# A change to a kernel

A Trainium2 kernel in raw Bass for eight cores. Each change is traced through the code before it is run; then its result is given, and at the end why.

## The inputs

From the reference program:

~~~python
kernel_name = 'mk_recurrent_d1_jaxref_r8_26de62'
~~~

The reference program's inputs, by name, type and shape, before any split over the cores:

~~~text
L0_attn_hidden_states: float32 [2, 1024, 512]
L0_attn_up_w: float32 [128, 512]
L0_attn_gate_w: float32 [128, 512]
L0_attn_local_point: float32 [128]
L0_attn_local_approx_output: float32 [512, 128]
L0_attn_fuse_weight: float32 [512, 128, 6]
L0_attn_discount_factor: float32 [6]
L0_attn_ffn_gate_w: float32 [1248, 512]
L0_attn_ffn_up_w: float32 [1248, 512]
L0_attn_ffn_down_w: float32 [512, 1248]
L0_ffn_gate_t: int32 [1792, 512]
L0_ffn_up_t: int32 [1792, 512]
L0_ffn_down_t: int32 [512, 1792]
L0_ffn_gate_s: float32 [1792]
L0_ffn_up_s: float32 [1792]
L0_ffn_down_s: float32 [512]
~~~

## The kernel

This version passes the check below.

~~~python
import math
from contextlib import ExitStack
import concourse.bass as bass
from concourse import mybir
P = 128
F32 = mybir.dt.float32
F32R = mybir.dt.float32r
F16 = mybir.dt.float16
I32 = mybir.dt.int32
ALU = mybir.AluOpType
ACT = mybir.ActivationFunctionType
CORES = 8
ALL_ROWS = 2048
ROWS = ALL_ROWS // CORES
RT = ROWS // P
H = 512
KT = H // P
S = 128
G = 6
FA, FB = 1792, 1248
JA = FA // P
JB = (FB + P - 1) // P
CW = KT * P
CHUNK = 3 * CW
GATE, UP, DOWN = PARTS = tuple(slice(i * CW, (i + 1) * CW) for i in range(3))
ORDER = "BBABABAABAABABAABAABAAAB"
UNITS = len(ORDER)
NTH = [ORDER[:u].count(ORDER[u]) for u in range(UNITS)]
UNIT_A = [u for u in range(UNITS) if ORDER[u] == "A"]
UNIT_B = [u for u in range(UNITS) if ORDER[u] == "B"]
assert len(UNIT_A) == JA and len(UNIT_B) == JB
RAW = 6
INTS = 4
WD = 4
WB = 4
HB = 3
WARM = 20
SPLIT = 2
TERM_AFTER = {u: n // 2 for n, u in enumerate(UNIT_A) if n % 2 == 0}
FUSE_AFTER = {u: n // 2 for n, u in enumerate(UNIT_A) if n % 2 == 1}
XS = 2.0 ** 11
HALF = H // 2
EPS = 1e-5
KEEP = 2.5
RESULTS = ((0, slice(0, H)), (1, slice(0, HALF)), (1, slice(HALF, H)))
GSC, USC, LP, DISC = 0, JA, 2 * JA, 2 * JA + 1
VEC = 2 * JA + 1 + G
def build(nc, x, wA, wB, wlocal, wfuse, vec, dscale, out):
    with ExitStack() as ctx:
        def sb(name, shape, dt):
            return ctx.enter_context(nc.sbuf_tensor(name, shape, dt))
        def psum(name):
            return ctx.enter_context(nc.psum_tensor(name, [P, 512], F32))
        def sem(name):
            return ctx.enter_context(nc.semaphore(name))
        xrow = sb("xrow", [P, RT, H], F32)
        xn = sb("xn", [P, RT, H], F32)
        res = xn
        xhi = sb("xhi", [P, KT, ROWS], F32R)
        xlo = sb("xlo", [P, KT, ROWS], F32R)
        xhi16 = sb("xhi16", [P, KT, ROWS], F16)
        xlo16 = sb("xlo16", [P, KT, ROWS], F16)
        bn = sb("bn", [P, RT, 6], F32)
        mv = sb("mv", [P, RT, 2], F32)
        negm = sb("negm", [P, 1], F32)
        rstd = sb("rstd", [P, RT], F32)
        eps = sb("eps", [P, 1], F32)
        unused = sb("unused", [P, 2], F32)
        ident = sb("ident", [P, P], F32)
        idle = sb("idle", [P, ROWS], F16)
        raw = sb("raw", [P, RAW, CHUNK], F32)
        wint = sb("wint", [P, INTS, 2 * CW], F16)
        wdown = sb("wdown", [P, WD, CW], F32R)
        whi = sb("whi", [P, WB, CHUNK], F32R)
        wlo = sb("wlo", [P, WB, CHUNK], F32R)
        lraw = sb("lraw", [P, 2 * CW], F32)
        lhi = sb("lhi", [P, 2 * CW], F32R)
        llo = sb("llo", [P, 2 * CW], F32R)
        fraw = sb("fraw", [P, G + 1, H], F32)
        fhi = sb("fhi", [P, G + 1, H], F32R)
        flo = sb("flo", [P, G + 1, H], F32R)
        vecs = sb("vecs", [P, VEC], F32)
        em = sb("em", [P, G], F32)
        euler = sb("euler", [P, G], F32)
        minus = sb("minus", [P, G], F32)
        dsb = sb("dsb", [P, H], F32)
        sg = sb("sg", [P, 2, ROWS], F32)
        h32 = sb("h32", [P, 2, ROWS], F32)
        hhi = sb("hhi", [P, HB, ROWS], F32R)
        hlo = sb("hlo", [P, HB, ROWS], F32R)
        up = sb("up", [P, 2, ROWS], F32)
        delta = sb("delta", [P, ROWS], F32)
        near = sb("near", [P, ROWS], F32)
        thi = sb("thi", [P, G + 1, ROWS], F32R)
        tlo = sb("tlo", [P, G + 1, ROWS], F32R)
        g = lraw[:, :].rearrange("p (i h) -> p i h", i=RT)
        late = sb("late", [P, HALF], F32)
        pair = [(psum(f"gate{i}"), psum(f"up{i}")) for i in range(2)]
        acc_a = [psum(f"acc_a{i}") for i in range(RT)]
        acc_b = [psum(f"acc_b{i}") for i in range(RT)]
        last_bank = pair[1][0]
        s_x = [sem(f"s_x{i}") for i in range(RT)]
        s_vec = sem("s_vec")
        s_ds = sem("s_ds")
        s_local = [sem(f"s_local{i}") for i in range(2)]
        s_fuse = [sem(f"s_fuse{m}") for m in range(G + 1)]
        s_part = [[sem(f"s_part{u}_{p}") for p in range(3)] for u in range(SPLIT)]
        s_raw = [sem(f"s_raw{i}") for i in range(RAW)]
        s_out = [sem(f"s_out{i}") for i in range(RT + 1)]
        s_eps = sem("s_eps")
        s_idle = sem("s_idle")
        s_xhi16 = sem("s_xhi16")
        s_xlo16 = sem("s_xlo16")
        s_scales = sem("s_scales")
        s_zero = sem("s_zero")
        s_id = sem("s_id")
        s_bn = sem("s_bn")
        s_ag = sem("s_ag")
        s_sd = sem("s_sd")
        s_neg = sem("s_neg")
        s_rs = sem("s_rs")
        s_xn = [sem(f"s_xn{i}") for i in range(RT)]
        s_T = sem("s_T")
        s_xhi = sem("s_xhi")
        s_xlo = sem("s_xlo")
        s_lhi = sem("s_lhi")
        s_llo = sem("s_llo")
        s_em = sem("s_em")
        s_pow = sem("s_pow")
        s_fhi = sem("s_fhi")
        s_flo = sem("s_flo")
        s_int = sem("s_int")
        s_wdown = sem("s_wdown")
        s_whi = sem("s_whi")
        s_wlo = sem("s_wlo")
        s_gate = sem("s_gate")
        s_up = sem("s_up")
        s_silu = sem("s_silu")
        s_free = sem("s_free")
        s_hhi = sem("s_hhi")
        s_hlo = sem("s_hlo")
        s_down = sem("s_down")
        s_dve = sem("s_dve")
        s_term = sem("s_term")
        s_ascaled = sem("s_ascaled")
        s_g = sem("s_g")
        s_s = sem("s_s")
        s_res = sem("s_res")
        block = ctx.enter_context(nc.Block())
        def banks(u):
            return pair[(u + 1) % 2]
        def landed(u, part):
            if u < SPLIT:
                return s_part[u][part], 16
            return s_raw[u % RAW], 16 * (u // RAW + (u % RAW >= SPLIT))
        def turned(i):
            return acc_b[i][:, :].rearrange("p (k r) -> p k r", k=KT)
        @block.sync
        def _(sp):
            def source(u):
                n = NTH[u]
                return (wA if ORDER[u] == "A" else wB)[:, n * CHUNK:(n + 1) * CHUNK]
            def target(u):
                to = raw[:, u % RAW, :]
                return to.bitcast(I32) if ORDER[u] == "A" else to
            for i in range(RT):
                sp.dma_start(xrow[:, i, :], x[i * P:(i + 1) * P, :]).then_inc(s_x[i], 16)
            for n in range(2):
                part = slice((1 - n) * CW, (2 - n) * CW)
                sp.dma_start(lraw[:, part], wlocal[:, part]).then_inc(s_local[n], 16)
            for u in range(SPLIT):
                for p, part in enumerate(PARTS):
                    sp.dma_start(target(u)[:, part], source(u)[:, part]).then_inc(s_part[u][p], 16)
            for u in range(SPLIT, UNITS):
                before = u - RAW
                if before >= 0:
                    if ORDER[before] == "A":
                        sp.wait_ge(s_int, NTH[before] + 1)
                        sp.wait_ge(s_wdown, NTH[before] + 1)
                    else:
                        sp.wait_ge(s_wlo, 3 * NTH[before] + 3)
                sp.dma_start(target(u), source(u)).then_inc(s_raw[u % RAW], 16)
                if u in FUSE_AFTER:
                    m = FUSE_AFTER[u]
                    sp.dma_start(fraw[:, m, :], wfuse[:, m * H:(m + 1) * H]).then_inc(s_fuse[m], 16)
            sp.dma_start(dsb[:, :], dscale).then_inc(s_ds, 16)
            for n, (i, cols) in enumerate(RESULTS):
                sp.wait_ge(s_res, n + 1)
                sp.dma_start(out[i * P:(i + 1) * P, cols], res[:, i, cols]).then_inc(s_out[n], 16)
            for n in range(len(RESULTS)):
                sp.wait_ge(s_out[n], 16)
        @block.gpsimd
        def _(pool):
            pool.memset(ident[:, :], 0.0).then_inc(s_zero, 1)
            pool.wait_ge(s_zero, 1)
            pool.affine_select(out=ident[:, :], in_=ident[:, :], compare_op=ALU.not_equal, fill=1.0, base=0,
                               pattern=[[-1, P]], channel_multiplier=1).then_inc(s_id, 1)
            pool.memset(euler[:, :], math.e).then_inc(s_pow, 1)
            pool.wait_ge(s_neg, 1)
            pool.wait_ge(s_rs, 1)
            pool.tensor_scalar(xn[:, 0, :], xrow[:, 0, :], negm[:, 0:1], rstd[:, 0:1], ALU.add, ALU.mult)\
                .then_inc(s_xn[0], 1)
            for n in range(2):
                part = slice((1 - n) * CW, (2 - n) * CW)
                pool.wait_ge(s_local[n], 16)
                pool.tensor_scalar(lhi[:, part], lraw[:, part], 1.0, 1.0, ALU.mult, ALU.mult).then_inc(s_lhi, 1)
            pool.wait_ge(s_vec, 16)
            pool.tensor_scalar(minus[:, :], vecs[:, DISC:DISC + G], -1.0, 1.0, ALU.mult, ALU.mult).then_inc(s_pow, 1)
            pool.wait_ge(s_pow, 2)
            pool.tensor_tensor(minus[:, 1:G], minus[:, 1:G], vecs[:, DISC:DISC + G - 1], ALU.add).then_inc(s_pow, 1)
            pool.wait_ge(s_pow, 3)
            pool.tensor_tensor(em[:, :], euler[:, :], minus[:, :], ALU.pow).then_inc(s_em, 1)
        @block.scalar
        def _(act):
            def integers_down(u):
                a = NTH[u]
                act.wait_ge(*landed(u, 2))
                if a >= WD:
                    act.wait_ge(s_down, UNIT_A[a - WD] + 1)
                act.activation(wdown[:, a % WD, :], raw[:, u % RAW, DOWN].bitcast(I32), ACT.Copy).then_inc(s_wdown, 1)
            def weights_high(u, p):
                b = NTH[u]
                act.wait_ge(*landed(u, p))
                if b >= WB and p == 0:
                    act.wait_ge(s_down, UNIT_B[b - WB] + 1)
                act.activation(whi[:, b % WB, PARTS[p]], raw[:, u % RAW, PARTS[p]], ACT.Copy).then_inc(s_whi, 1)
            def fuse_high(m):
                act.wait_ge(s_fuse[m], 16)
                act.activation(fhi[:, m, :], fraw[:, m, :], ACT.Copy).then_inc(s_fhi, 1)
            act.dma_start(vecs[:, :], vec).then_inc(s_vec, 16)
            act.wait_ge(s_eps, 1)
            act.activation(unused[:, 0:1], eps[:, :], ACT.Sqrt)
            for i in range(RT):
                act.wait_ge(s_ag, i + 1)
                act.activation(rstd[:, i:i + 1], mv[:, i, 1:2], ACT.Sqrt, bias=eps[:, 0:1]).then_inc(s_sd, 1)
                if i == 0:
                    act.activation(negm[:, :], mv[:, 0, 0:1], ACT.Copy, scale=-1.0).then_inc(s_neg, 1)
            for i in range(RT):
                act.wait_ge(s_T, i + 1)
                act.activation(xhi[:, :, i * P:(i + 1) * P], turned(i), ACT.Copy).then_inc(s_xhi, 1)
            act.activation(unused[:, 1:2], eps[:, :], ACT.Silu)
            weights_high(0, 0)
            weights_high(0, 1)
            for i in range(RT):
                act.wait_ge(s_xlo, i + 1)
                act.activation(xhi16[:, :, i * P:(i + 1) * P], turned(i), ACT.Copy, scale=XS).then_inc(s_xhi16, 1)
            weights_high(0, 2)
            for p in range(3):
                weights_high(1, p)
            act.wait_ge(s_scales, 2)
            for u in range(UNITS):
                coming = ORDER[u + 2] if u + 2 < UNITS else None
                act.wait_ge(s_gate, u + 2)
                act.activation(sg[:, u % 2, :], banks(u)[0][:, 0:ROWS], ACT.Silu,
                               scale=vecs[:, GSC + NTH[u]:GSC + NTH[u] + 1] if ORDER[u] == "A" else 1.0).then_inc(s_silu, 1)
                if coming == "B":
                    weights_high(u + 2, 0)
                act.wait_ge(s_free, u + 2)
                if u >= HB:
                    act.wait_ge(s_down, u - HB + 1)
                act.activation(hhi[:, u % HB, :], h32[:, u % 2, :], ACT.Copy).then_inc(s_hhi, 1)
                if coming == "A":
                    integers_down(u + 2)
                if coming == "B":
                    weights_high(u + 2, 1)
                    weights_high(u + 2, 2)
                if u in FUSE_AFTER:
                    fuse_high(FUSE_AFTER[u])
            for i in range(RT):
                act.wait_ge(s_ascaled, i + 1)
                act.activation(g[:, i, :], g[:, i, :], ACT.Silu).then_inc(s_g, 1)
        @block.vector
        def _(dve):
            steps = [0]
            def link(ins):
                steps[0] += 1
                ins.then_inc(s_dve, 1)
                dve.wait_ge(s_dve, steps[0])
            def stats(i):
                dve.wait_ge(s_x[i], 16)
                dve.bn_stats(bn[:, i, :], xrow[:, i, :]).then_inc(s_bn, 1)
            def aggregate(i):
                dve.wait_ge(s_bn, i + 1)
                dve.bn_aggr(mv[:, i, :], bn[:, i, :]).then_inc(s_ag, 1)
            def inverse(i):
                dve.wait_ge(s_sd, i + 1)
                dve.reciprocal(rstd[:, i:i + 1], rstd[:, i:i + 1]).then_inc(s_rs, 1)
            def local_low(n):
                part = slice((1 - n) * CW, (2 - n) * CW)
                dve.wait_ge(s_lhi, n + 1)
                dve.tensor_tensor(llo[:, part], lraw[:, part], lhi[:, part].bitcast(F32), ALU.subtract).then_inc(s_llo, 1)
            def weights_low(u, p):
                b, part = NTH[u], PARTS[p]
                if b >= WB and p == 0:
                    dve.wait_ge(s_down, UNIT_B[b - WB] + 1)
                dve.wait_ge(s_whi, 3 * b + p + 1)
                dve.tensor_tensor(wlo[:, b % WB, part], raw[:, u % RAW, part], whi[:, b % WB, part].bitcast(F32),
                                  ALU.subtract).then_inc(s_wlo, 1)
            def integers(u):
                a = NTH[u]
                dve.wait_ge(*landed(u, 1))
                if a >= INTS:
                    dve.wait_ge(s_up, UNIT_A[a - INTS] + 2)
                dve.tensor_scalar(wint[:, a % INTS, :], raw[:, u % RAW, 0:2 * CW].bitcast(I32), 1.0, None, ALU.mult)\
                    .then_inc(s_int, 1)
            def fuse_low(m):
                dve.wait_ge(s_fhi, m + 1)
                dve.tensor_tensor(flo[:, m, :], fraw[:, m, :], fhi[:, m, :].bitcast(F32), ALU.subtract).then_inc(s_flo, 1)
            def local_out():
                distance, projection = banks(-1)
                dve.wait_ge(s_gate, 1)
                dve.tensor_scalar(delta[:, :], distance[:, 0:ROWS], vecs[:, LP:LP + 1], None, ALU.subtract).then_inc(s_dve, 1)
                dve.wait_ge(s_up, 1)
                dve.tensor_scalar(up[:, 0, :], projection[:, 0:ROWS], 1.0, None, ALU.mult).then_inc(s_free, 1)
                steps[0] += 1
                dve.wait_ge(s_dve, steps[0])
                link(dve.scalar_tensor_tensor(out=near[:, :], in0=delta[:, :], scalar=KEEP, in1=delta[:, :],
                                              op0=ALU.is_le, op1=ALU.mult))
                link(dve.scalar_tensor_tensor(out=near[:, :], in0=delta[:, :], scalar=-KEEP, in1=near[:, :],
                                              op0=ALU.is_ge, op1=ALU.mult))
                dve.wait_ge(s_free, 1)
            def term(m):
                old, new = up[:, (m + 1) % 2, :], up[:, m % 2, :]
                if m:
                    if m == 1:
                        dve.wait_ge(s_em, 1)
                    link(dve.scalar_tensor_tensor(out=new, in0=old, scalar=em[:, m - 1:m], in1=(near if m == 5 else delta)[:, :],
                                                  op0=ALU.mult, op1=ALU.mult))
                link(dve.tensor_scalar(thi[:, m, :], new, 1.0, None, ALU.mult))
                dve.tensor_tensor(tlo[:, m, :], new, thi[:, m, :].bitcast(F32), ALU.subtract).then_inc(s_term, 1)
            dve.memset(idle[:, :], 0.0).then_inc(s_idle, 1)
            dve.memset(eps[:, :], EPS).then_inc(s_eps, 1)
            stats(0)
            aggregate(0)
            stats(1)
            inverse(0)
            aggregate(1)
            inverse(1)
            dve.wait_ge(s_rs, 2)
            dve.tensor_scalar(xn[:, 1, :], xrow[:, 1, :], mv[:, 1, 0:1], rstd[:, 1:2], ALU.subtract, ALU.mult)\
                .then_inc(s_xn[1], 1)
            for i in range(RT):
                rows = slice(i * P, (i + 1) * P)
                dve.wait_ge(s_xhi, i + 1)
                dve.tensor_tensor(xlo[:, :, rows], turned(i), xhi[:, :, rows].bitcast(F32), ALU.subtract).then_inc(s_xlo, 1)
            local_low(0)
            local_low(1)
            weights_low(0, 0)
            weights_low(0, 1)
            dve.wait_ge(s_vec, 16)
            for scales in (slice(GSC, GSC + JA), slice(USC, USC + JA)):
                dve.tensor_scalar(vecs[:, scales], vecs[:, scales], 1.0 / XS, None, ALU.mult).then_inc(s_scales, 1)
            local_out()
            for i in range(RT):
                rows = slice(i * P, (i + 1) * P)
                dve.wait_ge(s_xhi16, i + 1)
                dve.scalar_tensor_tensor(out=xlo16[:, :, rows], in0=turned(i), scalar=XS, in1=xhi16[:, :, rows],
                                         op0=ALU.mult, op1=ALU.subtract).then_inc(s_xlo16, 1)
            weights_low(0, 2)
            for p in range(3):
                weights_low(1, p)
            dve.wait_ge(s_scales, 2)
            for u in range(UNITS):
                coming = ORDER[u + 2] if u + 2 < UNITS else None
                dve.wait_ge(s_up, u + 2)
                dve.wait_ge(s_silu, u + 1)
                dve.scalar_tensor_tensor(out=h32[:, u % 2, :], in0=banks(u)[1][:, 0:ROWS],
                                         scalar=vecs[:, USC + NTH[u]:USC + NTH[u] + 1] if ORDER[u] == "A" else 1.0,
                                         in1=sg[:, u % 2, :], op0=ALU.mult, op1=ALU.mult).then_inc(s_free, 1)
                if coming == "A":
                    integers(u + 2)
                if coming == "B":
                    weights_low(u + 2, 0)
                dve.wait_ge(s_hhi, u + 1)
                dve.tensor_tensor(hlo[:, u % HB, :], h32[:, u % 2, :], hhi[:, u % HB, :].bitcast(F32), ALU.subtract)\
                    .then_inc(s_hlo, 1)
                if coming == "B":
                    weights_low(u + 2, 1)
                    weights_low(u + 2, 2)
                if u in TERM_AFTER:
                    term(TERM_AFTER[u])
                if u in FUSE_AFTER:
                    fuse_low(FUSE_AFTER[u])
            dve.wait_ge(s_ds, 16)
            dve.wait_ge(s_down, UNIT_A[-1] + 1)
            for i in range(RT):
                dve.tensor_tensor(g[:, i, :], acc_a[i][:, :], dsb[:, :], ALU.mult).then_inc(s_ascaled, 1)
            def scaled(dst, part, i, cols):
                link(dve.tensor_tensor(dst, part, g[:, i, cols], ALU.mult))
            dve.wait_ge(s_g, RT)
            for n, (i, cols) in enumerate(RESULTS):
                if n < 2:
                    dve.wait_ge(s_s, n + 1)
                scaled(res[:, i, cols], acc_b[i][:, cols], i, cols)
                whole = dve.tensor_tensor(res[:, i, cols], res[:, i, cols], xrow[:, i, cols], ALU.add)
                if n < 2:
                    whole.then_inc(s_res, 1)
                else:
                    link(whole)
                    dve.wait_ge(s_s, n + 1)
                    scaled(late[:, :], last_bank[:, 0:HALF], i, cols)
                    dve.tensor_tensor(res[:, i, cols], res[:, i, cols], late[:, :], ALU.add).then_inc(s_res, 1)
        @block.tensor
        def _(pe):
            def keep_warm(n):
                for _ in range(n):
                    pe.matmul(pair[1][0][:, 0:ROWS], idle[:, 0:P], idle[:, :], start=True, stop=True)
            def times(bank, w, rows, first=False, final=False):
                for k in range(KT):
                    ins = pe.matmul(bank[:, 0:ROWS], w[:, k * P:(k + 1) * P], rows[:, k, :],
                                    start=(first and k == 0), stop=(final and k == KT - 1))
                return ins
            def local():
                distance, projection = banks(-1)
                far, near_by = slice(CW, 2 * CW), slice(0, CW)
                pe.wait_ge(s_xhi, RT)
                pe.wait_ge(s_lhi, 1)
                times(distance, lhi[:, far], xhi, first=True)
                pe.wait_ge(s_lhi, 2)
                times(projection, lhi[:, near_by], xhi, first=True)
                pe.wait_ge(s_llo, 1)
                times(distance, llo[:, far], xhi)
                pe.wait_ge(s_xlo, RT)
                times(distance, lhi[:, far], xlo, final=True).then_inc(s_gate, 1)
                times(projection, lhi[:, near_by], xlo)
                pe.wait_ge(s_llo, 2)
                times(projection, llo[:, near_by], xhi, final=True).then_inc(s_up, 1)
            def gate_up(u):
                n = NTH[u]
                if u >= 1:
                    pe.wait_ge(s_free, u)
                gate, up_bank = banks(u)
                if ORDER[u] == "A":
                    w = wint[:, n % INTS, :]
                    pe.wait_ge(s_int, n + 1)
                    if n == 0:
                        pe.wait_ge(s_xlo16, RT)
                    times(gate, w[:, GATE], xhi16, first=True)
                    times(gate, w[:, GATE], xlo16, final=True).then_inc(s_gate, 1)
                    times(up_bank, w[:, UP], xhi16, first=True)
                    times(up_bank, w[:, UP], xlo16, final=True).then_inc(s_up, 1)
                else:
                    hi, lo = whi[:, n % WB, :], wlo[:, n % WB, :]
                    pe.wait_ge(s_wlo, 3 * n + 1)
                    times(gate, hi[:, GATE], xhi, first=True)
                    times(gate, hi[:, GATE], xlo)
                    times(gate, lo[:, GATE], xhi, final=True).then_inc(s_gate, 1)
                    pe.wait_ge(s_wlo, 3 * n + 2)
                    times(up_bank, hi[:, UP], xhi, first=True)
                    times(up_bank, hi[:, UP], xlo)
                    times(up_bank, lo[:, UP], xhi, final=True).then_inc(s_up, 1)
            def down_passes(u):
                n = NTH[u]
                if ORDER[u] == "A":
                    wd = wdown[:, n % WD, :]
                    return [(hhi, wd), (hlo, wd)]
                wd = whi[:, n % WB, DOWN]
                return [(hhi, wd), (hlo, wd), (hhi, wlo[:, n % WB, DOWN])]
            def down(u):
                n = NTH[u]
                pe.wait_ge(s_hlo, u + 1)
                if ORDER[u] == "A":
                    pe.wait_ge(s_wdown, n + 1)
                    acc, last = acc_a, n == JA - 1
                else:
                    pe.wait_ge(s_wlo, 3 * n + 3)
                    if n == 0:
                        pe.wait_ge(s_xlo16, RT)
                    acc, last = acc_b, False
                passes = down_passes(u)
                for i in range(RT):
                    for p, (h, w) in enumerate(passes):
                        ins = pe.matmul(acc[i][:, :], h[:, u % HB, i * P:(i + 1) * P], w,
                                        start=(n == 0 and p == 0), stop=(last and p == len(passes) - 1))
                ins.then_inc(s_down, 1)
            def taylor_and_last_down(bank, i, cols, start):
                rows, u = slice(i * P, (i + 1) * P), UNITS - 1
                for m in range(G + 1):
                    for p, (a, w) in enumerate(((thi, fhi), (tlo, fhi), (thi, flo))):
                        pe.matmul(bank, a[:, m, rows], w[:, m, cols], start=(start and m == 0 and p == 0), stop=False)
                pe.wait_ge(s_hlo, UNITS)
                passes = down_passes(u)
                for p, (h, w) in enumerate(passes):
                    ins = pe.matmul(bank, h[:, u % HB, rows], w[:, cols], start=False, stop=(p == len(passes) - 1))
                ins.then_inc(s_s, 1)
            pe.wait_ge(s_idle, 1)
            keep_warm(WARM)
            pe.wait_ge(s_id, 1)
            for i in range(RT):
                pe.wait_ge(s_xn[i], 1)
                for k in range(KT):
                    ins = pe.transpose(acc_b[i][:, k * P:(k + 1) * P], xn[:, i, k * P:(k + 1) * P], ident[:, :])
                ins.then_inc(s_T, 1)
            local()
            for u in range(UNITS):
                gate_up(u)
                if u >= 2:
                    down(u - 2)
            down(UNITS - 2)
            pe.wait_ge(s_wlo, 3 * JB)
            pe.wait_ge(s_term, G + 1)
            pe.wait_ge(s_flo, G + 1)
            for n, (i, cols) in enumerate(RESULTS):
                if n == 2:
                    pe.wait_ge(s_free, UNITS)
                taylor_and_last_down(last_bank[:, 0:HALF] if n == 2 else acc_b[i][:, cols], i, cols, n == 2)
def kernel(**inputs):
    import numpy as np
    import concourse.bacc as bacc
    from concourse.bass_utils import run_bass_kernel_spmd as run
    def pad_tiles(w, tiles):
        return np.concatenate([w, np.zeros((tiles * P - w.shape[0], w.shape[1]), w.dtype)])
    def first(w, tiles):
        return pad_tiles(w, tiles).reshape(tiles, P, KT, P).transpose(3, 0, 2, 1).reshape(P, tiles, CW)
    def second(w, tiles):
        return pad_tiles(w.T, tiles).reshape(tiles, P, H).transpose(1, 0, 2)
    def chunks(gate, up, down, tiles):
        return np.stack([first(gate, tiles), first(up, tiles), second(down, tiles)], axis=2).reshape(P, tiles * CHUNK)
    a = {k: np.asarray(v) for k, v in inputs.items()}
    shared = {
        "wA": chunks(a["L0_ffn_gate_t"], a["L0_ffn_up_t"], a["L0_ffn_down_t"], JA),
        "wB": chunks(a["L0_attn_ffn_gate_w"], a["L0_attn_ffn_up_w"], a["L0_attn_ffn_down_w"], JB),
        "wlocal": np.concatenate([first(a["L0_attn_up_w"], 1)[:, 0], first(a["L0_attn_gate_w"], 1)[:, 0]], axis=1),
        "wfuse": np.concatenate([a["L0_attn_local_approx_output"].T[:, None], a["L0_attn_fuse_weight"].transpose(1, 2, 0)],
                                axis=1).reshape(P, (G + 1) * H),
        "vec": np.concatenate([a["L0_ffn_gate_s"].reshape(JA, P).T, a["L0_ffn_up_s"].reshape(JA, P).T,
                               a["L0_attn_local_point"].reshape(P, 1),
                               np.broadcast_to(a["L0_attn_discount_factor"], (P, G))], axis=1),
        "dscale": np.broadcast_to(a["L0_ffn_down_s"], (P, H)),
    }
    shared = {k: np.ascontiguousarray(v) for k, v in shared.items()}
    rows = a["L0_attn_hidden_states"].reshape(CORES, ROWS, H)
    maps = [{"x": np.ascontiguousarray(rows[c]), **shared} for c in range(CORES)]
    nc = bacc.Bacc("TRN2", target_bir_lowering=False, num_devices=CORES)
    order = ("x", "wA", "wB", "wlocal", "wfuse", "vec", "dscale")
    args = [nc.dram_tensor(f"in_{k}", maps[0][k].shape, mybir.dt.from_np(maps[0][k].dtype), kind="ExternalInput").ap()
            for k in order]
    out = nc.dram_tensor("out", (ROWS, H), F32, kind="ExternalOutput").ap()
    build(nc, *args, out)
    r = run(nc, [{f"in_{k}": v for k, v in m.items()} for m in maps], core_ids=list(range(CORES)))
    return np.concatenate([r.results[c]["out"] for c in range(CORES)]).reshape(2, ALL_ROWS // 2, H)
~~~

## The check

Each version is built for the chip and then run in the instruction-level simulator with its race detector on. The run must end, and the outputs must be finite and agree with the reference within bounds. A version can fail by a data race, a semaphore race, a deadlock, NaN or inf, wrong values, a read of memory that it has not written, or a refusal by the build. The simulator fills memory that was never written with NaN and refuses most reads of bytes that still belong to an earlier tile.

## Change 1, to the kernel above

~~~diff
--- before.py
+++ after.py
@@ -23,7 +23,7 @@
 CW = KT * P
 CHUNK = 3 * CW
 GATE, UP, DOWN = PARTS = tuple(slice(i * CW, (i + 1) * CW) for i in range(3))
-ORDER = "BBABABAABAABABAABAABAAAB"
+ORDER = "BBBABAABAABAABABAABAAAAB"
 UNITS = len(ORDER)
 NTH = [ORDER[:u].count(ORDER[u]) for u in range(UNITS)]
 UNIT_A = [u for u in range(UNITS) if ORDER[u] == "A"]
@@ -34,10 +34,12 @@
 WD = 4
 WB = 4
 HB = 3
-WARM = 20
-SPLIT = 2
+WARM = 24
+FILL = 2
+SPLIT = 3
 TERM_AFTER = {u: n // 2 for n, u in enumerate(UNIT_A) if n % 2 == 0}
 FUSE_AFTER = {u: n // 2 for n, u in enumerate(UNIT_A) if n % 2 == 1}
+LOCAL_PARTS = (slice(CW, CW + CW // 2), slice(CW + CW // 2, 2 * CW), slice(0, CW))
 XS = 2.0 ** 11
 HALF = H // 2
 EPS = 1e-5
@@ -60,7 +62,7 @@
         xlo = sb("xlo", [P, KT, ROWS], F32R)
         xhi16 = sb("xhi16", [P, KT, ROWS], F16)
         xlo16 = sb("xlo16", [P, KT, ROWS], F16)
-        bn = sb("bn", [P, RT, 6], F32)
+        bn = sb("bn", [P, RT, 2, 6], F32)
         mv = sb("mv", [P, RT, 2], F32)
         negm = sb("negm", [P, 1], F32)
         rstd = sb("rstd", [P, RT], F32)
@@ -96,13 +98,14 @@
         g = lraw[:, :].rearrange("p (i h) -> p i h", i=RT)
         late = sb("late", [P, HALF], F32)
         pair = [(psum(f"gate{i}"), psum(f"up{i}")) for i in range(2)]
-        acc_a = [psum(f"acc_a{i}") for i in range(RT)]
-        acc_b = [psum(f"acc_b{i}") for i in range(RT)]
+        turned = ctx.enter_context(nc.psum_tensor("turned", [P, KT, 512], F32))
+        acc_a = [turned[:, i, :] for i in range(RT)]
+        acc_b = [turned[:, RT + i, :] for i in range(RT)]
         last_bank = pair[1][0]
-        s_x = [sem(f"s_x{i}") for i in range(RT)]
+        s_x = [[sem(f"s_x{i}_{n}") for n in range(2)] for i in range(RT)]
         s_vec = sem("s_vec")
         s_ds = sem("s_ds")
-        s_local = [sem(f"s_local{i}") for i in range(2)]
+        s_local = [sem(f"s_local{i}") for i in range(3)]
         s_fuse = [sem(f"s_fuse{m}") for m in range(G + 1)]
         s_part = [[sem(f"s_part{u}_{p}") for p in range(3)] for u in range(SPLIT)]
         s_raw = [sem(f"s_raw{i}") for i in range(RAW)]
@@ -121,7 +124,8 @@
         s_rs = sem("s_rs")
         s_xn = [sem(f"s_xn{i}") for i in range(RT)]
         s_T = sem("s_T")
-        s_xhi = sem("s_xhi")
+        s_xhi_act = sem("s_xhi_act")
+        s_xhi_dve = sem("s_xhi_dve")
         s_xlo = sem("s_xlo")
         s_lhi = sem("s_lhi")
         s_llo = sem("s_llo")
@@ -131,8 +135,8 @@
         s_flo = sem("s_flo")
         s_int = sem("s_int")
         s_wdown = sem("s_wdown")
-        s_whi = sem("s_whi")
-        s_wlo = sem("s_wlo")
+        s_whi = [sem(f"s_whi{p}") for p in range(3)]
+        s_wlo = [sem(f"s_wlo{p}") for p in range(3)]
         s_gate = sem("s_gate")
         s_up = sem("s_up")
         s_silu = sem("s_silu")
@@ -153,8 +157,9 @@
             if u < SPLIT:
                 return s_part[u][part], 16
             return s_raw[u % RAW], 16 * (u // RAW + (u % RAW >= SPLIT))
-        def turned(i):
-            return acc_b[i][:, :].rearrange("p (k r) -> p k r", k=KT)
+        halves = [slice(n * HALF, (n + 1) * HALF) for n in range(2)]
+        def both(n):
+            return slice(2 * n, 2 * n + 2)
         @block.sync
         def _(sp):
             def source(u):
@@ -163,14 +168,14 @@
             def target(u):
                 to = raw[:, u % RAW, :]
                 return to.bitcast(I32) if ORDER[u] == "A" else to
-            for i in range(RT):
-                sp.dma_start(xrow[:, i, :], x[i * P:(i + 1) * P, :]).then_inc(s_x[i], 16)
-            for n in range(2):
-                part = slice((1 - n) * CW, (2 - n) * CW)
+            for i, n in ((0, 0), (0, 1), (1, 1)):
+                sp.dma_start(xrow[:, i, halves[n]], x[i * P:(i + 1) * P, halves[n]]).then_inc(s_x[i][n], 16)
+            for n, part in enumerate(LOCAL_PARTS):
                 sp.dma_start(lraw[:, part], wlocal[:, part]).then_inc(s_local[n], 16)
-            for u in range(SPLIT):
-                for p, part in enumerate(PARTS):
-                    sp.dma_start(target(u)[:, part], source(u)[:, part]).then_inc(s_part[u][p], 16)
+            for u, p in ((0, 0), (0, 1), (1, 0), (1, 1), (0, 2), (2, 0), (2, 1), (1, 2), (2, 2)):
+                sp.dma_start(target(u)[:, PARTS[p]], source(u)[:, PARTS[p]]).then_inc(s_part[u][p], 16)
+                if u == 0 and p == 1:
+                    sp.dma_start(vecs[:, :], vec).then_inc(s_vec, 16)
             for u in range(SPLIT, UNITS):
                 before = u - RAW
                 if before >= 0:
@@ -178,7 +183,7 @@
                         sp.wait_ge(s_int, NTH[before] + 1)
                         sp.wait_ge(s_wdown, NTH[before] + 1)
                     else:
-                        sp.wait_ge(s_wlo, 3 * NTH[before] + 3)
+                        sp.wait_ge(s_wlo[2], NTH[before] + 1)
                 sp.dma_start(target(u), source(u)).then_inc(s_raw[u % RAW], 16)
                 if u in FUSE_AFTER:
                     m = FUSE_AFTER[u]
@@ -200,8 +205,7 @@
             pool.wait_ge(s_rs, 1)
             pool.tensor_scalar(xn[:, 0, :], xrow[:, 0, :], negm[:, 0:1], rstd[:, 0:1], ALU.add, ALU.mult)\
                 .then_inc(s_xn[0], 1)
-            for n in range(2):
-                part = slice((1 - n) * CW, (2 - n) * CW)
+            for n, part in enumerate(LOCAL_PARTS):
                 pool.wait_ge(s_local[n], 16)
                 pool.tensor_scalar(lhi[:, part], lraw[:, part], 1.0, 1.0, ALU.mult, ALU.mult).then_inc(s_lhi, 1)
             pool.wait_ge(s_vec, 16)
@@ -223,11 +227,11 @@
                 act.wait_ge(*landed(u, p))
                 if b >= WB and p == 0:
                     act.wait_ge(s_down, UNIT_B[b - WB] + 1)
-                act.activation(whi[:, b % WB, PARTS[p]], raw[:, u % RAW, PARTS[p]], ACT.Copy).then_inc(s_whi, 1)
+                act.activation(whi[:, b % WB, PARTS[p]], raw[:, u % RAW, PARTS[p]], ACT.Copy).then_inc(s_whi[p], 1)
             def fuse_high(m):
                 act.wait_ge(s_fuse[m], 16)
                 act.activation(fhi[:, m, :], fraw[:, m, :], ACT.Copy).then_inc(s_fhi, 1)
-            act.dma_start(vecs[:, :], vec).then_inc(s_vec, 16)
+            act.dma_start(xrow[:, 1, halves[0]], x[P:2 * P, halves[0]]).then_inc(s_x[1][0], 16)
             act.wait_ge(s_eps, 1)
             act.activation(unused[:, 0:1], eps[:, :], ACT.Sqrt)
             for i in range(RT):
@@ -235,21 +239,21 @@
                 act.activation(rstd[:, i:i + 1], mv[:, i, 1:2], ACT.Sqrt, bias=eps[:, 0:1]).then_inc(s_sd, 1)
                 if i == 0:
                     act.activation(negm[:, :], mv[:, 0, 0:1], ACT.Copy, scale=-1.0).then_inc(s_neg, 1)
-            for i in range(RT):
-                act.wait_ge(s_T, i + 1)
-                act.activation(xhi[:, :, i * P:(i + 1) * P], turned(i), ACT.Copy).then_inc(s_xhi, 1)
+            for k in (0, 2):
+                act.wait_ge(s_T, k + 1)
+                act.activation(xhi[:, k, :], turned[:, k, 0:ROWS], ACT.Copy).then_inc(s_xhi_act, 1)
             act.activation(unused[:, 1:2], eps[:, :], ACT.Silu)
             weights_high(0, 0)
             weights_high(0, 1)
-            for i in range(RT):
-                act.wait_ge(s_xlo, i + 1)
-                act.activation(xhi16[:, :, i * P:(i + 1) * P], turned(i), ACT.Copy, scale=XS).then_inc(s_xhi16, 1)
-            weights_high(0, 2)
-            for p in range(3):
-                weights_high(1, p)
-            act.wait_ge(s_scales, 2)
+            for n in range(2):
+                act.wait_ge(s_xlo, n + 1)
+                act.activation(xhi16[:, both(n), :], turned[:, both(n), 0:ROWS], ACT.Copy, scale=XS).then_inc(s_xhi16, 1)
+            weights_high(1, 0)
+            weights_high(1, 1)
             for u in range(UNITS):
                 coming = ORDER[u + 2] if u + 2 < UNITS else None
+                if u == UNIT_A[0]:
+                    act.wait_ge(s_scales, 2)
                 act.wait_ge(s_gate, u + 2)
                 act.activation(sg[:, u % 2, :], banks(u)[0][:, 0:ROWS], ACT.Silu,
                                scale=vecs[:, GSC + NTH[u]:GSC + NTH[u] + 1] if ORDER[u] == "A" else 1.0).then_inc(s_silu, 1)
@@ -264,6 +268,9 @@
                 if coming == "B":
                     weights_high(u + 2, 1)
                     weights_high(u + 2, 2)
+                if u == 0:
+                    weights_high(0, 2)
+                    weights_high(1, 2)
                 if u in FUSE_AFTER:
                     fuse_high(FUSE_AFTER[u])
             for i in range(RT):
@@ -276,26 +283,25 @@
                 steps[0] += 1
                 ins.then_inc(s_dve, 1)
                 dve.wait_ge(s_dve, steps[0])
-            def stats(i):
-                dve.wait_ge(s_x[i], 16)
-                dve.bn_stats(bn[:, i, :], xrow[:, i, :]).then_inc(s_bn, 1)
+            def stats(i, n):
+                dve.wait_ge(s_x[i][n], 16)
+                dve.bn_stats(bn[:, i, n, :], xrow[:, i, halves[n]]).then_inc(s_bn, 1)
             def aggregate(i):
-                dve.wait_ge(s_bn, i + 1)
-                dve.bn_aggr(mv[:, i, :], bn[:, i, :]).then_inc(s_ag, 1)
+                dve.wait_ge(s_bn, 2 * i + 2)
+                dve.bn_aggr(mv[:, i, :], bn[:, i, :, :]).then_inc(s_ag, 1)
             def inverse(i):
                 dve.wait_ge(s_sd, i + 1)
                 dve.reciprocal(rstd[:, i:i + 1], rstd[:, i:i + 1]).then_inc(s_rs, 1)
-            def local_low(n):
-                part = slice((1 - n) * CW, (2 - n) * CW)
-                dve.wait_ge(s_lhi, n + 1)
+            def local_low(part, pieces):
+                dve.wait_ge(s_lhi, pieces)
                 dve.tensor_tensor(llo[:, part], lraw[:, part], lhi[:, part].bitcast(F32), ALU.subtract).then_inc(s_llo, 1)
             def weights_low(u, p):
                 b, part = NTH[u], PARTS[p]
                 if b >= WB and p == 0:
                     dve.wait_ge(s_down, UNIT_B[b - WB] + 1)
-                dve.wait_ge(s_whi, 3 * b + p + 1)
+                dve.wait_ge(s_whi[p], b + 1)
                 dve.tensor_tensor(wlo[:, b % WB, part], raw[:, u % RAW, part], whi[:, b % WB, part].bitcast(F32),
-                                  ALU.subtract).then_inc(s_wlo, 1)
+                                  ALU.subtract).then_inc(s_wlo[p], 1)
             def integers(u):
                 a = NTH[u]
                 dve.wait_ge(*landed(u, 1))
@@ -308,17 +314,19 @@
                 dve.tensor_tensor(flo[:, m, :], fraw[:, m, :], fhi[:, m, :].bitcast(F32), ALU.subtract).then_inc(s_flo, 1)
             def local_out():
                 distance, projection = banks(-1)
+                dve.wait_ge(s_vec, 16)
                 dve.wait_ge(s_gate, 1)
                 dve.tensor_scalar(delta[:, :], distance[:, 0:ROWS], vecs[:, LP:LP + 1], None, ALU.subtract).then_inc(s_dve, 1)
                 dve.wait_ge(s_up, 1)
                 dve.tensor_scalar(up[:, 0, :], projection[:, 0:ROWS], 1.0, None, ALU.mult).then_inc(s_free, 1)
                 steps[0] += 1
                 dve.wait_ge(s_dve, steps[0])
+                dve.wait_ge(s_free, 1)
+            def nearby():
                 link(dve.scalar_tensor_tensor(out=near[:, :], in0=delta[:, :], scalar=KEEP, in1=delta[:, :],
                                               op0=ALU.is_le, op1=ALU.mult))
                 link(dve.scalar_tensor_tensor(out=near[:, :], in0=delta[:, :], scalar=-KEEP, in1=near[:, :],
                                               op0=ALU.is_ge, op1=ALU.mult))
-                dve.wait_ge(s_free, 1)
             def term(m):
                 old, new = up[:, (m + 1) % 2, :], up[:, m % 2, :]
                 if m:
@@ -330,35 +338,36 @@
                 dve.tensor_tensor(tlo[:, m, :], new, thi[:, m, :].bitcast(F32), ALU.subtract).then_inc(s_term, 1)
             dve.memset(idle[:, :], 0.0).then_inc(s_idle, 1)
             dve.memset(eps[:, :], EPS).then_inc(s_eps, 1)
-            stats(0)
+            stats(0, 0)
+            stats(0, 1)
             aggregate(0)
-            stats(1)
+            stats(1, 0)
             inverse(0)
+            stats(1, 1)
             aggregate(1)
             inverse(1)
             dve.wait_ge(s_rs, 2)
-            dve.tensor_scalar(xn[:, 1, :], xrow[:, 1, :], mv[:, 1, 0:1], rstd[:, 1:2], ALU.subtract, ALU.mult)\
-                .then_inc(s_xn[1], 1)
-            for i in range(RT):
-                rows = slice(i * P, (i + 1) * P)
-                dve.wait_ge(s_xhi, i + 1)
-                dve.tensor_tensor(xlo[:, :, rows], turned(i), xhi[:, :, rows].bitcast(F32), ALU.subtract).then_inc(s_xlo, 1)
-            local_low(0)
-            local_low(1)
+            for n in range(2):
+                dve.tensor_scalar(xn[:, 1, halves[n]], xrow[:, 1, halves[n]], mv[:, 1, 0:1], rstd[:, 1:2], ALU.subtract, ALU.mult)\
+                    .then_inc(s_xn[1], 1)
+            for k in (1, 3):
+                dve.wait_ge(s_T, k + 1)
+                dve.tensor_scalar(xhi[:, k, :], turned[:, k, 0:ROWS], 1.0, None, ALU.mult).then_inc(s_xhi_dve, 1)
+            for n in range(2):
+                dve.wait_ge(s_xhi_act, n + 1)
+                dve.wait_ge(s_xhi_dve, n + 1)
+                dve.tensor_tensor(xlo[:, both(n), :], turned[:, both(n), 0:ROWS], xhi[:, both(n), :].bitcast(F32), ALU.subtract)\
+                    .then_inc(s_xlo, 1)
+            local_low(slice(CW, 2 * CW), 2)
+            local_low(slice(0, CW), 3)
             weights_low(0, 0)
             weights_low(0, 1)
+            local_out()
+            weights_low(1, 0)
+            weights_low(1, 1)
             dve.wait_ge(s_vec, 16)
             for scales in (slice(GSC, GSC + JA), slice(USC, USC + JA)):
                 dve.tensor_scalar(vecs[:, scales], vecs[:, scales], 1.0 / XS, None, ALU.mult).then_inc(s_scales, 1)
-            local_out()
-            for i in range(RT):
-                rows = slice(i * P, (i + 1) * P)
-                dve.wait_ge(s_xhi16, i + 1)
-                dve.scalar_tensor_tensor(out=xlo16[:, :, rows], in0=turned(i), scalar=XS, in1=xhi16[:, :, rows],
-                                         op0=ALU.mult, op1=ALU.subtract).then_inc(s_xlo16, 1)
-            weights_low(0, 2)
-            for p in range(3):
-                weights_low(1, p)
             dve.wait_ge(s_scales, 2)
             for u in range(UNITS):
                 coming = ORDER[u + 2] if u + 2 < UNITS else None
@@ -377,6 +386,16 @@
                 if coming == "B":
                     weights_low(u + 2, 1)
                     weights_low(u + 2, 2)
+                if u == 0:
+                    weights_low(0, 2)
+                    for n in range(2):
+                        dve.wait_ge(s_xhi16, n + 1)
+                        dve.scalar_tensor_tensor(out=xlo16[:, both(n), :], in0=turned[:, both(n), 0:ROWS], scalar=XS,
+                                                 in1=xhi16[:, both(n), :], op0=ALU.mult, op1=ALU.subtract).then_inc(s_xlo16, 1)
+                if u == 1:
+                    weights_low(1, 2)
+                if u == 2:
+                    nearby()
                 if u in TERM_AFTER:
                     term(TERM_AFTER[u])
                 if u in FUSE_AFTER:
@@ -410,42 +429,57 @@
                     ins = pe.matmul(bank[:, 0:ROWS], w[:, k * P:(k + 1) * P], rows[:, k, :],
                                     start=(first and k == 0), stop=(final and k == KT - 1))
                 return ins
-            def local():
+            def some(bank, w, rows, k, first=False, final=False):
+                return pe.matmul(bank[:, 0:ROWS], w[:, k * P:(k + 1) * P], rows[:, k, :], start=first, stop=final)
+            def local_and_first():
                 distance, projection = banks(-1)
+                gate, up_bank = banks(0)
                 far, near_by = slice(CW, 2 * CW), slice(0, CW)
-                pe.wait_ge(s_xhi, RT)
-                pe.wait_ge(s_lhi, 1)
-                times(distance, lhi[:, far], xhi, first=True)
-                pe.wait_ge(s_lhi, 2)
+                for k in range(KT):
+                    pe.wait_ge(s_lhi, k // 2 + 1)
+                    pe.wait_ge(s_xhi_dve if k % 2 else s_xhi_act, k // 2 + 1)
+                    some(distance, lhi[:, far], xhi, k, first=(k == 0))
+                keep_warm(FILL)
+                pe.wait_ge(s_lhi, 3)
                 times(projection, lhi[:, near_by], xhi, first=True)
+                for k in range(KT):
+                    pe.wait_ge(s_xlo, k // 2 + 1)
+                    some(distance, lhi[:, far], xlo, k)
+                times(projection, lhi[:, near_by], xlo)
                 pe.wait_ge(s_llo, 1)
-                times(distance, llo[:, far], xhi)
-                pe.wait_ge(s_xlo, RT)
-                times(distance, lhi[:, far], xlo, final=True).then_inc(s_gate, 1)
-                times(projection, lhi[:, near_by], xlo)
+                times(distance, llo[:, far], xhi, final=True).then_inc(s_gate, 1)
+                pe.wait_ge(s_whi[0], 1)
+                times(gate, whi[:, 0, GATE], xhi, first=True)
                 pe.wait_ge(s_llo, 2)
                 times(projection, llo[:, near_by], xhi, final=True).then_inc(s_up, 1)
+                pe.wait_ge(s_whi[1], 1)
+                times(up_bank, whi[:, 0, UP], xhi, first=True)
+                times(gate, whi[:, 0, GATE], xlo)
+                pe.wait_ge(s_wlo[0], 1)
+                times(gate, wlo[:, 0, GATE], xhi, final=True).then_inc(s_gate, 1)
+                times(up_bank, whi[:, 0, UP], xlo)
+                pe.wait_ge(s_wlo[1], 1)
+                times(up_bank, wlo[:, 0, UP], xhi, final=True).then_inc(s_up, 1)
             def gate_up(u):
                 n = NTH[u]
-                if u >= 1:
-                    pe.wait_ge(s_free, u)
+                pe.wait_ge(s_free, u)
                 gate, up_bank = banks(u)
                 if ORDER[u] == "A":
                     w = wint[:, n % INTS, :]
                     pe.wait_ge(s_int, n + 1)
                     if n == 0:
-                        pe.wait_ge(s_xlo16, RT)
+                        pe.wait_ge(s_xlo16, 2)
                     times(gate, w[:, GATE], xhi16, first=True)
                     times(gate, w[:, GATE], xlo16, final=True).then_inc(s_gate, 1)
                     times(up_bank, w[:, UP], xhi16, first=True)
                     times(up_bank, w[:, UP], xlo16, final=True).then_inc(s_up, 1)
                 else:
                     hi, lo = whi[:, n % WB, :], wlo[:, n % WB, :]
-                    pe.wait_ge(s_wlo, 3 * n + 1)
+                    pe.wait_ge(s_wlo[0], n + 1)
                     times(gate, hi[:, GATE], xhi, first=True)
                     times(gate, hi[:, GATE], xlo)
                     times(gate, lo[:, GATE], xhi, final=True).then_inc(s_gate, 1)
-                    pe.wait_ge(s_wlo, 3 * n + 2)
+                    pe.wait_ge(s_wlo[1], n + 1)
                     times(up_bank, hi[:, UP], xhi, first=True)
                     times(up_bank, hi[:, UP], xlo)
                     times(up_bank, lo[:, UP], xhi, final=True).then_inc(s_up, 1)
@@ -463,9 +497,9 @@
                     pe.wait_ge(s_wdown, n + 1)
                     acc, last = acc_a, n == JA - 1
                 else:
-                    pe.wait_ge(s_wlo, 3 * n + 3)
+                    pe.wait_ge(s_wlo[2], n + 1)
                     if n == 0:
-                        pe.wait_ge(s_xlo16, RT)
+                        pe.wait_ge(s_xlo16, 2)
                     acc, last = acc_b, False
                 passes = down_passes(u)
                 for i in range(RT):
@@ -486,18 +520,20 @@
             pe.wait_ge(s_idle, 1)
             keep_warm(WARM)
             pe.wait_ge(s_id, 1)
-            for i in range(RT):
-                pe.wait_ge(s_xn[i], 1)
-                for k in range(KT):
-                    ins = pe.transpose(acc_b[i][:, k * P:(k + 1) * P], xn[:, i, k * P:(k + 1) * P], ident[:, :])
-                ins.then_inc(s_T, 1)
-            local()
-            for u in range(UNITS):
+            pe.wait_ge(s_xn[0], 1)
+            for k in range(KT):
+                pe.transpose(turned[:, k, 0:P], xn[:, 0, k * P:(k + 1) * P], ident[:, :])
+            for k in range(KT):
+                pe.wait_ge(s_xn[1], k // 2 + 1)
+                pe.transpose(turned[:, k, P:2 * P], xn[:, 1, k * P:(k + 1) * P], ident[:, :]).then_inc(s_T, 1)
+            keep_warm(FILL)
+            local_and_first()
+            for u in range(1, UNITS):
                 gate_up(u)
                 if u >= 2:
                     down(u - 2)
             down(UNITS - 2)
-            pe.wait_ge(s_wlo, 3 * JB)
+            pe.wait_ge(s_wlo[2], JB)
             pe.wait_ge(s_term, G + 1)
             pe.wait_ge(s_flo, G + 1)
             for n, (i, cols) in enumerate(RESULTS):
~~~

### Trace

1. Diff, in order.
   - ORDER: new, 24 letters. B sits at 0,1,2,4,7,10,13,15,18,23 (10 = JB), and A takes the other 14 = JA.
   - WARM 24, FILL 2, SPLIT 3, LOCAL_PARTS of three pieces.
   - `bn` becomes [P,RT,2,6].
   - `turned` is one PSUM tensor of 4 banks; acc_a is banks 0,1 of it and acc_b is banks 2,3.
   - s_x becomes 2x2 and s_local 3. s_xhi splits into s_xhi_act and s_xhi_dve. s_whi and s_wlo become one semaphore per part.
   - SP: half loads of x, nine part loads, vec load moved here, slot-reuse wait on s_wlo[2].
   - Pool: three local pieces.
   - ACT: second-row half load, xhi for k=0,2, xhi16 by bank pairs; high DOWN of units 0 and 1 moved to the end of u=0.
   - DVE: stats by halves, xn[1] by halves, xhi for k=1,3, xlo by pairs. `weights_low(0,2)` and xlo16 move into u=0, `weights_low(1,2)` into u=1, `nearby` into u=2.
   - PE: transposes by k, `local_and_first`, loop from 1.

2. Counts of `landed` with SPLIT=3. Units 0..2 use s_part. u=3,4,5 give 16*(0+1)=16. u=6 gives 16*(1+0)=16, the first increment of s_raw[0]. u=9 gives 32, the second of s_raw[3]. The nine SP pairs cover all of 3x3. These agree.

3. PSUM. pair takes 4 banks and `turned` 4 x 512 fp32, so 8 in all. `turned[:, k, :]` is bank k. Can ACT and DVE meet in one bank? ACT reads bank 0 after s_T>=1 and bank 2 after s_T>=3; DVE reads 1 and 3. DVE xlo n=0 reads banks 0,1 after s_xhi_act>=1, while ACT is at most in bank 2. DVE xlo n=1 needs s_xhi_act>=2, so ACT has left bank 2. ACT xhi16 n=0 (banks 0,1) needs s_xlo>=1, with DVE by then in 2,3. xlo16 follows s_xhi16 of its own pair, so ACT is then in the other pair or finished. PE's last transpose into bank k carries s_T=k+1, and PE completes matmuls in order. No meeting.

4. Do down matmuls overwrite `turned` before xlo16 has read it? down(0) is B with n=0 and holds `pe.wait_ge(s_xlo16, 2)`. The A downs come later in PE order. Closed by that wait.

5. Statistics. s_bn counts 1,2 for row 0, and `aggregate(0)` waits for 2; row 1 waits for 4. xn[1] halves give s_xn[1]=1,2 against PE's `k // 2 + 1`: k=0,1 read columns 0..255, k=2,3 the second half. All written first.

6. Startup progress. DVE runs low(0,0), low(0,1), local_out. PE's s_gate=1 needs s_llo>=1 (before those), and s_up=1 needs s_whi[0]>=1 and s_llo>=2. PE's unit 0 then needs s_wlo[0]>=1 and s_wlo[1]>=1, both issued before local_out. FILL writes pair[1][0], the gate bank of unit 0, later restarted with first=True. No cycle.

7. Per-part counters. Does the n-th increment of each belong to the n-th B unit? For parts 0 and 1 DVE runs units 0, 1, then 2 at u=0 (coming = ORDER[2] = "B"). In order.

8. Part 2, ACT at u=0: under `if coming == "B"` it runs `weights_high(2, 1)` and `weights_high(2, 2)`, and only then `if u == 0:` `weights_high(0, 2)`, `weights_high(1, 2)`. So s_whi[2]=1 is unit 2, 2 is unit 0, 3 is unit 1. DVE's weights_low(2,2) has b=2 and waits s_whi[2]>=3, so all three highs are finished. ACT reaches them with no wait on DVE beyond s_free>=2, already given by h32 of u=0. No deadlock and no wrong operand there.

9. Part 2, DVE at u=0: weights_low(2,2) comes first (s_wlo[2]=1), then `weights_low(0, 2)` (2), then the xlo16 pair. At u=1 comes `weights_low(1, 2)` (3). The order is 2,0,1, while the consumers assume 0,1,2.

10. Consumer SP. For u=6, before=0 is B: `sp.wait_ge(s_wlo[2], NTH[before] + 1)` is >=1. Unit 2's low meets it. The DMA then writes all of raw[:,0,:], while DVE's next instruction weights_low(0,2) reads raw[:,0,DOWN]. Does anything else order them? SP's stream up to there holds no other semaphore wait. Nothing does.

11. Consumer SP, u=7, before=1: the wait is >=2, met by weights_low(0,2). weights_low(1,2), which reads raw[:,1,DOWN], stands behind both xlo16 instructions and then u=1's `dve.wait_ge(s_up, 3)`, s_silu, h32, `integers(3)` and hlo. The load of unit 7 into raw slot 1 is issued well before that read and is free to overwrite the bytes. Where it does, unit 1's wlo DOWN would be computed from unit 7's weights. before=2 waits >=3, which comes after everything.

12. Consumer PE. down(0) waits s_wlo[2]>=1, met by unit 2, but also s_xlo16>=2, issued on DVE behind weights_low(0,2), whose queue is FIFO; that cover is incidental. down(1) runs after gate_up(3) with s_free>=3, s_int>=1, s_hlo>=2 and s_wlo[2]>=2. All of these are signalled before weights_low(1,2) in DVE's program (h32, integers(3), hlo of u=1, then low(1,2)). So PE's read of wlo[:,1,DOWN] is not ordered behind its write. gate_up(3)'s matmuls give time but no order. down(2) waits >=3, which is correct.

13. Is it a semaphore race instead? All increments of s_wlo[2] come from DVE in one fixed order, so each wait is met by a determined increment, just the wrong one. The fault falls on memory.

14. Remaining places. `nearby` at u=2 precedes term(5) and uses delta from local_out. The first scaled A unit is 3, and s_scales is waited before it on ACT. Pool reads vecs columns from DISC on, disjoint from the scaled ones. The tail wait s_wlo[2]>=10 counts all. `bn` grows by 48 bytes.

15. Weighing: the missing order for raw slot 0 exists on every schedule. The DMA of unit 6 and DVE's low(0,2) are both released by the same increment, and the same holds one step worse for slot 1. The race detector should name the raw buffer at u=0. Wrong numbers from slot 1 would come only after that. Forecast: a data race.

Verdict before the run: it fails with a data race (chance of passing: 4 in 100).

### Result

The version failed with a data race.

~~~text
RaceCondition: Single-core race (core 0)
WRITE(raw) without proper synchronization with prior op READ(raw) which is DVE instruction #32, but this WRITE is only synchronized with DVE instructions through #31. The current op is SDMA packets on HWDGE queue of SP (qSPDynamicHW) engines 0,1,2,3,4,5,6,7,8,9,10,11,12,13,14,15 (#20 on engine 0).
Prior Instruction I-484 : DVE TensorTensor wait:S[s_whi2]>=1 out=[dt.float32r@wlo_set+1024:[[6144, 128], [1, 512]]] in=[dt.float32@raw_set+1024:[[9216, 128], [1, 512]], dt.float32@whi_set+1024:[[6144, 128], [1, 512]]] op=AluOpType.subtract  update:S[s_wlo2]++1
Current Instruction I-73 :  SP DMACopy wait:S[s_wlo2]>=1 out=[dt.int32@raw_set:[[9216, 128], [1, 1536]]] in=[dt.int32@in_wA_set+3072:[[21504, 128], [1, 1536]]] queue=qSPDynamicHW mode=Copy oob_is_err=True cce_op=AluOpType.bypass single_packet=False ant_dge_precooked=True  update:S[s_raw0]+=16
~~~

## Trying a fix

Steps 9 and 10 found this: the WRITE (I-73, the load of unit 6) waits `s_wlo2>=1`, which unit 2 meets as DVE #31, while the READ I-484, #32, is `weights_low(0, 2)`. Part 2 must count units 0, 1, 2 on both engines; that also mends steps 11 and 12.

~~~diff
--- before.py
+++ after.py
@@ -268,8 +268,8 @@
                 if coming == "B":
                     weights_high(u + 2, 1)
+                    if u == 0:
+                        weights_high(0, 2)
+                        weights_high(1, 2)
                     weights_high(u + 2, 2)
-                if u == 0:
-                    weights_high(0, 2)
-                    weights_high(1, 2)
                 if u in FUSE_AFTER:
                     fuse_high(FUSE_AFTER[u])
@@ -386,5 +386,6 @@
                 if coming == "B":
                     weights_low(u + 2, 1)
-                    weights_low(u + 2, 2)
+                    if u > 0:
+                        weights_low(u + 2, 2)
                 if u == 0:
                     weights_low(0, 2)
@@ -395,4 +396,5 @@
                 if u == 1:
                     weights_low(1, 2)
+                    weights_low(2, 2)
                 if u == 2:
                     nearby()
~~~

Both engines now produce part 2 as 0, 1, 2, then 4 onward, so the waits of SP, `down` and `weights_low` name the right units. The low part of unit 2 is finished at `u == 1`, and `down(2)` follows `gate_up(4)`. ACT supplies all three high parts at `u == 0` without waiting for the moved DVE work, so no cycle appears. No count or space total grows. A fault elsewhere that the first race hid remains the main risk; a pass is likely. Chance of passing: 91 in 100.

The patched version passed the check.

The run confirms that the reported race is gone and that the moved work brings no deadlock or wrong value in the simulator; the patched version was not run on a chip. The patch cures the fault by order alone, with no wait added. It gives up only the early place of unit 2's DOWN parts; the deferral of units 0 and 1 stays. No run tested the ACT hunk alone. The code shows no other place to mend.

## Why change 1 failed

The deciding rule is in the code: a counter compared with NTH+1 names a unit only if its increments come in NTH order. The earlier kernel used one `s_wlo` counter and ran every part of units 0 and 1 before the loop, so 3*NTH+3 named the right unit.

The rule binds `s_whi[2]` as well. With only the DVE order restored, the waits for 1 and 2 would be met by the copies of units 2 and 0.

A chip has no order here either. Slot 0's window is about one DVE instruction against DMA start-up latency, while slot 1's is longer and could corrupt weights (not run).

The trace in hindsight. The forecast of a data race was right. Steps 8 to 10 decided it.

Step 1's list of B units, "B sits at 0,1,2,4,7,10,13,15,18,23", is right. The totals 10 and 14 stand. Step 15 is loose where it says that the DMA of unit 6 and `weights_low(0, 2)` "are both released by the same increment". That increment of `s_wlo[2]` releases only the DMA. `weights_low(0, 2)` waits on `s_whi[2]`, already satisfied by then, and merely stands next in DVE's queue. The missing order is the same.

The slot 1 overwrite (step 11) and the early `down(1)` read (step 12) were not reported. Both follow from the printed lines. The patched version has neither, because `weights_low(1, 2)`, still at u=1, now supplies the second increment of `s_wlo[2]`, the one that both waits ask for.

To carry over. When a shared counter is split per part and some producers are moved later, list the order of increments on each new counter and check that every wait of the form NTH+1 is met only once the unit it means has counted, or that another wait or the queue order covers it, buffer-reuse waits on the DMA queue included.
